# A change to a kernel

A Trainium2 kernel in raw Bass for eight cores. Each change is traced through the code before it is run; then its result is given, and at the end why.

## The inputs

From the reference program:

~~~python
kernel_name = 'mk_adj_preln_d1_adj_r2_325dd4'
~~~

The reference program's inputs, by name, type and shape, before any split over the cores:

~~~text
x: float32 [128, 120, 512]
adj: float32 [120, 120]
L0_gnn_W1: float32 [512, 128]
L0_gnn_b1: float32 [128]
L0_gnn_W2: float32 [128, 512]
L0_gnn_b2: float32 [512]
L0_gnn_g_w: float32 [128, 120]
L0_gnn_g_b: float32 [128]
L0_gnn_th_w: float32 [128, 120]
L0_gnn_th_b: float32 [128]
L0_gnn_ph_w: float32 [128, 120]
L0_gnn_ph_b: float32 [128]
L0_gnn_wo_w: float32 [120, 128]
L0_gnn_wo_b: float32 [120]
L0_gnn_bn_gamma: float32 [120]
L0_gnn_bn_beta: float32 [120]
L0_gnn_bn_mean: float32 [120]
L0_gnn_bn_var: float32 [120]
~~~

## The kernel

This version passes the check below. Parts that the changes do not touch are left out, as marked.

~~~python
import itertools
from contextlib import ExitStack
import numpy as np
import concourse.bass as bass
from concourse import mybir
from concourse.alu_op_type import AluOpType as ALU
F32, F32R = mybir.dt.float32, mybir.dt.float32r
ACT = mybir.ActivationFunctionType
AX = mybir.AxisListType.X
# ... lines 10 to 15 stand in the diff
STEPS = N - 2
FACTORS = 7
LEAF = 15
LEAF_AT = LEAF + 1
SWEEP_AT = LEAF_AT + 24
SLOTS = 12
SCHEDULE = (("Lk X2", "S", "rS", "A1", "Ln dp", "", "", "c", "cL c2", "Lmax e2", "t3 rE", "dlt"),
            ("", "", "", "", "den", "", "", "rden", "ns", "o", "nf f o2", "thr X1 rc2"))
LATE = ("Lk", "X2")
LATE_FROM = 52
SWEEPS = 48
TRIED_FIRST, TRIED, TRIED_LAST = 10, 16, 8
TRIED_MOST = max(TRIED_FIRST, TRIED, TRIED_LAST)
REFINE, LEAF_REFINE = (1, 3), 2
RUN = 15
RUNS = N // RUN
EPS = 2.0 ** -24
LN_EPS = 1e-5
BN_EPS = 1e-5
def shape_constants():
    p = np.arange(P)[:, None]
    n = np.arange(N)[None, :]
    parts = {
        "ident": p == np.arange(P)[None, :],
        "ones": np.ones((P, P)),
# ... lines 41 to 54 left out
class Chain:
    def __init__(self, engine, sem):
        self.engine, self.sem, self.n = engine, sem, 0
# ... lines 58 to 60 left out
    def wait(self, back=0):
        if self.n > back:
            self.engine.wait_ge(self.sem, self.n - back)
    def link(self, ins):
        self.mark(ins)
        self.wait()
# ... lines 67 to 70 left out
def gnn_block(nc, x, adj, W1, b1, W2, b2, g_w, g_b, th_w, th_b, ph_w, ph_b, wo_w, wo_b,
              bn_gamma, bn_beta, bn_mean, bn_var, consts, out):
    _, at = shape_constants()
    with ExitStack() as ctx:
# ... lines 75 to 78 left out
        def sem(name):
            return ctx.enter_context(nc.semaphore(name))
        bank = [ctx.enter_context(nc.psum_tensor(f"bank{i}", [P, 512], F32)) for i in range(8)]
# ... lines 82 to 84 left out
        ident, ones, above = (const(k) for k in ("ident", "ones", "above"))
        last, index, row_no, frac, spread, tiny = (
            const(k) for k in ("last", "index", "row", "frac", "spread", "tiny"))
        w1_sb = sb("w1_sb", P, DC, HID)
        w2_sb = sb("w2_sb", P, D)
        b2_row = sb("b2_row", 1, D)
        b2_all = sb("b2_all", P, D)
        b1_col = sb("b1_col", P, 1)
        gwb = sb("gwb", P, N1)
        thb = sb("thb", P, N1)
        phb = sb("phb", P, N1)
        wo_sb = sb("wo_sb", P, HID)
        bn = sb("bn", P, 8)
        bnw = sb("bnw", P, 8)
        woS = sb("woS", P, HID)
# ... lines 100 to 102 left out
        id1 = sb("id1", P, N1)
# ... lines 104 to 109 left out
        F = sb("F", P, 3 * (STEPS + 2) + 1)
# ... lines 111 to 167 left out
        PP = sb("PP", P, RUN + 1, 2 * RUNS)
        rP = sb("rP", P, RUN + 1, 2 * RUNS)
# ... lines 170 to 183 left out
        Y = sb("Y", P, BATCH * HID)
        yb = sb("yb", P, 2, HID)
# ... lines 186 to 194 left out
        w2H = sbr("w2H", P, D)
        w2L = sbr("w2L", P, D)
        fw = sb("fw", P, 3, HID)
        fwH = sbr("fwH", P, 3, HID)
        fwL = sbr("fwL", P, 3, HID)
# ... lines 200 to 216 left out
        s_setv = sem("setup_on_dve")
        s_ls = sem("leaf_sign_ready")
        s_bn = sem("batch_norm_ready")
# ... lines 220 to 231 left out
        s_xms = sem("x_factor_ready")
        s_colp = sem("column_half_updated")
        s_col = sem("column_updated")
        s_pg = sem("p_ready")
        s_qg = sem("q_ready")
        s_row = sem("update_rows")
        s_xrow = sem("update_x_rows")
        s_rx = sem("x_rows_copied")
        s_Aq = sem("matrix_half_updated")
        s_A = sem("matrix_updated")
        s_end = sem("first_entry")
        s_T = sem("tridiagonal_row_ready_and_spread")
        s_V = sem("reflectors_ready")
        s_G = sem("reflector_dots")
        s_L = sem("reflector_factor_ready")
        s_pw = sem("power_product")
        s_pc = sem("power_copied")
        s_Q = sem("transform_ready")
        s_lw = sem("leaf_square_ready")
        s_lr = sem("leaf_root_ready")
        s_leaf = sem("leaf_step")
        s_lm = sem("leaf_entry_before_last_ready")
        s_ld = sem("leaf_entries_multiplied")
        s_dp = sem("leaf_mean_ready")
# ... lines 256 to 261 stand in the diff
        s_lp = sem("sweeps_joined_on_dve")
        s_lq = sem("sweeps_joined_on_pe")
        s_tb = sem("leaf_results_turned_and_spread")
        s_lam = sem("largest_eigenvalue_spread")
        s_ind = sem("shifts_compared")
        s_cs = sem("shifts_counted")
        s_xl = [sem("x_loaded_0"), sem("x_loaded_1")]
        s_ysum = sem("row_sum_ready")
        s_ymean = sem("row_mean_ready")
        s_yrelu = sem("relu_ready")
        s_ysq = sem("square_sum_ready")
        s_yrstd = sem("rstd_ready")
        s_ytr = sem("relu_transposed")
        s_yev = sem("relu_transpose_copied")
        s_ymm = sem("first_product")
        s_pool = sem("pool_step")
        s_act = sem("act_step")
        s_fold = sem("folded_weights_ready")
        s_fp = sem("weights_turned_and_copied")
        s_ur = sem("vectors_turned_and_multiplied")
        s_hmm = sem("h_product")
        s_h = sem("h_ready")
        s_yb = sem("first_product_fetched")
        s_omm = sem("out_product")
# ... lines 286 to 320 left out
        def _(sp):
            sp.dma_start(A0[0:N, :], adj).then_inc(s_adj, 16)
            sp.dma_start(C[:, :], consts).then_inc(s_adj, 16)
            for i, v in enumerate((bn_gamma, bn_beta, bn_mean, bn_var, wo_b)):
                sp.dma_start(bn[0:N, i:i + 1], column(v, N)).then_inc(s_w, 16)
            sp.dma_start(b1_col[:, :], column(b1, HID)).then_inc(s_w, 16)
            for t, w, b in ((gwb, g_w, g_b), (thb, th_w, th_b), (phb, ph_w, ph_b)):
                sp.dma_start(t[:, 0:N], w).then_inc(s_w, 16)
                sp.dma_start(t[:, N:N1], column(b, HID)).then_inc(s_w, 16)
            sp.dma_start(wo_sb[0:N, :], wo_w).then_inc(s_w, 16)
            sp.dma_start(w1_sb[:, :, :], W1.rearrange("(c p) h -> p c h", p=P)).then_inc(s_w, 16)
            sp.dma_start(w2_sb[:, :], W2).then_inc(s_w, 16)
            sp.dma_start(b2_row[:, :], b2.rearrange("(o d) -> o d", o=1)).then_inc(s_w, 16)
# ... lines 334 to 342 left out
            for b in range(2, BATCH):
# ... lines 344 to 353 left out
            for b in range(2, BATCH):
                store(b - 2, b % 2)
                load_res(b, b % 2, True)
            for par in range(2):
                store(BATCH - 2 + par, par)
            for par in range(2):
                sp.wait_ge(s_st[par], 16 * (BATCH // 2))
        @block.vector
        def _(dve):
# ... lines 363 to 381 left out
            ch.mark(dve.tensor_copy(unit, ident[0:N, 0:N - 1][:, ::-1]))
            ch.mark(dve.tensor_reduce(col[0:N, 0:1], A, AX, ALU.add))
            ch.link(TT(L1[0:N, :], A, ident[0:N, 0:N], ALU.mult))
            ch.link(dve.tensor_reduce(col[0:N, 1:2], L1[0:N, :], AX, ALU.add))
            ch.link(TT(col[0:N, 2:3], col[0:N, 0:1], col[0:N, 1:2], ALU.subtract))
# ... lines 387 to 389 left out
            TS(L2[0:N, :], ident[0:N, 0:N], col[0:N, 7:8], None, ALU.mult).then_inc(s_setv, 1)
            ch.link(STT(out=L1[0:N, :], in0=ident[0:N, 0:N], scalar=col[0:N, 3:4], in1=A,
# ... lines 392 to 397 left out
            ch.link(TT(LQ[0:N, 0:N], bank[1][0:N, 0:N], LQ[0:N, 0:N], ALU.add))
            A1 = LQ[0:N, 0:N]
            ch.link(STT(out=A1, in0=A1, scalar=0.5, in1=ident[0:N, 0:N], op0=ALU.mult, op1=ALU.subtract))
# ... lines 401 to 602 left out
                pick = by_row(count, n, K)
                ch.mark(STT(out=Q, in0=Q, scalar=-1e25, in1=pick, op0=ALU.max, op1=ALU.mult))
                yield
                ch.mark(STT(out=B, in0=B, scalar=-1e25, in1=pick, op0=ALU.max, op1=ALU.mult))
                yield
                ch.wait(back=1)
                ch.mark(dve.tensor_reduce(dn, Q, AX, ALU.add))
                yield
                ch.wait(back=1)
                ch.mark(dve.tensor_reduce(up, B, AX, ALU.add))
                yield
                ch.mark(TS(al, a, lam, None, ALU.subtract))
                yield
                ch.wait(back=1)
                ch.mark(dve.reciprocal(ev[:, 4, 0:n - 1], dn[:, 0:n - 1]))
                yield
                ch.mark(dve.reciprocal(ev[:, 3, 1:n], up[:, 1:n]))
                yield
            def runs_begin():
                ch.mark(dve.tensor_copy(NE[:, 0, :], nE2[:, 0:N]))
                ch.mark(dve.tensor_copy(NE[:, 1, 1:N], nE2[:, 1:N][:, ::-1]))
                ch.mark(dve.memset(NE[:, 1, 0:1], 0.0))
                ch.mark(dve.memset(ZZ[:, 0:2, :, :], 0.0))
                ch.mark(dve.memset(RR[:, :, 0:1], 1.0))
# ... lines 627 to 633 stand in the diff
                    return t.rearrange("p g (b i) -> p (g b) i", i=RUN)[:, :, i].unsqueeze(2).broadcast_to([P, 2 * RUNS, 2])
                ch.mark(TT(zs_[:, 0, :, :], ZZ[:, 0, :, :], at_(NE, 0), ALU.mult))
                for i in range(RUN):
                    if i == 0:
                        ch.wait(back=1)
                    else:
                        ch.wait()
                    ch.mark(TT(zt[:, :, :], ZZ[:, i + 1, :, :], at_(DD, i), ALU.mult))
                    if i + 1 < RUN:
                        ch.mark(TT(zs_[:, (i + 1) % 2, :, :], ZZ[:, i + 1, :, :], at_(NE, i + 1), ALU.mult))
                    ch.wait(back=1 if i + 1 < RUN else 0)
                    ch.mark(TT(ZZ[:, i + 2, :, :], zt[:, :, :], zs_[:, i % 2, :, :], ALU.add))
                ch.wait()
                ends = ZZ[:, RUN:RUN + 2, :, :].rearrange("p i (g b) v -> p i g b v", g=2)
                ch.mark(dve.reciprocal(rr[:, :], ends[:, 0, :, 0, 0]))
                ch.wait()
                ch.mark(STT(out=RR[:, :, 1], in0=rr[:, :], scalar=1e30, in1=ends[:, 1, :, 0, 0], op0=ALU.min, op1=ALU.mult))
                ch.wait()
                for b in range(1, RUNS - 1):
                    ch.mark(TT(ry[:, 0, :, :], ends[:, :, :, b, 0], RR[:, :, b].unsqueeze(1).broadcast_to([P, 2, 2]), ALU.mult))
                    ch.wait()
                    ch.mark(TT(ry[:, 1, :, :], ry[:, 0, :, :], ends[:, :, :, b, 1], ALU.add))
                    ch.wait()
                    ch.mark(dve.reciprocal(rr[:, :], ry[:, 1, 0, :]))
                    ch.wait()
                    ch.mark(STT(out=RR[:, :, b + 1], in0=rr[:, :], scalar=1e30, in1=ry[:, 1, 1, :], op0=ALU.min, op1=ALU.mult))
                    ch.wait()
# ... lines 661 to 667 stand in the diff
                def run_view(v):
                    return v.rearrange("p (b i) -> p b i", i=RUN)
                up, dn, ru, rd = (ev[:, i, 0:N] for i in range(1, 5))
                for g, q, r in ((0, dn, rd), (1, up[:, ::-1], ru[:, ::-1])):
                    ch.mark(STT(out=run_view(q), in0=side(rP, g, 0), scalar=1e25, in1=side(PP, g, 1), op0=ALU.min, op1=ALU.mult))
                    ch.mark(STT(out=run_view(r), in0=side(rP, g, 1), scalar=1e25, in1=side(PP, g, 0), op0=ALU.min, op1=ALU.mult))
            def twisted(ch, n, e, an, refine, al, ends_too):
                _, up, dn, ru, rd, z = (ev[:, i, 0:n] for i in range(6))
                ch.wait()
                gam, oh2 = ev[:, 6, 0:n], ev[:, 7, 0:n]
                cum = ev[:, 6, 1:n + 1]
                gs, yt, yb, Pd, Pu = (XB[:, i, 0:n] for i in range(5))
                FD, FU = XB[:, 5, 1:n + 1], XB[:, 6, 0:n]
                if ends_too:
                    ch.mark(dve.reciprocal(rd[:, n - 1:n], dn[:, n - 1:n]))
                    yield
                    ch.mark(dve.reciprocal(ru[:, 0:1], up[:, 0:1]))
                    yield
                ch.mark(TT(gam, dn, up, ALU.add))
                yield
                ch.wait()
                ch.mark(TT(gs, gam, al, ALU.subtract))
                yield
                ch.wait()
# ... lines 692 to 901 left out
            def begin_part(k, i):
                if (k, i) >= held[0] and next(begin, None) == "turn":
                    turns.append(k if i < 2 else k + 1)
                    held[0] = turns[-1], SLOTS - 3
# ... lines 906 to 974 left out
                did("S", dve.tensor_reduce(S, L0, AX, ALU.add))
            lc = Chain(dve, s_leaf)
            begin, held = leaf_begin(), [(LEAF_AT, SLOTS // 2)]
# ... lines 978 to 1056 left out
            ch.link(TT(TR[0:1, 1:1 + STEPS], TR[0:1, 1:1 + STEPS], xy[0:1, :], ALU.mult))
# ... lines 1058 to 1061 left out
            TT(V[0:N, :], ident[0:N, 1:N - 1][:, ::-1], V[0:N, :], ALU.subtract).then_inc(s_V, 1)
            dve.wait_ge(s_T, 2)
            ch.link(dve.tensor_copy(T[:, :], bank[3][:, 0:2 * N + 1]))
            VV = bank[2][0:STEPS, 0:STEPS]
            dve.wait_ge(s_G, 1)
            ch.link(TT(VL[0:STEPS, :], VV, ident[0:STEPS, 0:STEPS], ALU.mult))
            ch.link(dve.tensor_reduce(dg[0:STEPS, 0:1], VL[0:STEPS, :], AX, ALU.add))
            ch.link(dve.reciprocal(dg[0:STEPS, 1:2], dg[0:STEPS, 0:1]))
            ch.link(TS(dg[0:STEPS, 2:3], dg[0:STEPS, 1:2], -2.0, None, ALU.mult))
# ... lines 1071 to 1087 left out
            def leaf_signs():
# ... lines 1089 to 1300 left out
                lc.wait()
                lc.mark(TS(fac, fac, -1.0, None, ALU.add))
                yield
                lc.wait()
                lc.mark(TS(fac, fac, nz, 1.0, ALU.mult, ALU.add))
                yield
                lc.wait()
                dve.tensor_tensor(lf[:, 500:501], sgnS, fac, ALU.mult).then_inc(s_ls, 1)
                yield
            beside = itertools.chain(late_sweeps(), leaf_signs())
            for _ in bisect(ch, 2, N, a, e, an, bank[2][:, 0:1]):
                next(beside, None)
            for _ in beside:
                pass
            runs_begin()
            is_low, is_high, centre, quarter, reach_, step_, middle, move, below_ = (bi[:, i:i + 1] for i in range(14, 23))
            ch.mark(TT(is_high, is_high, is_low, ALU.subtract))
            ch.mark(TS(quarter, w, 0.25, None, ALU.mult))
            ch.mark(STT(out=centre, in0=w, scalar=0.5, in1=lo, op0=ALU.mult, op1=ALU.add))
            ch.wait(back=2)
            ch.mark(TS(is_low, is_high, 0.5, None, ALU.mult))
            ch.wait()
            ch.mark(STT(out=lam, in0=is_low, scalar=w, in1=centre, op0=ALU.mult, op1=ALU.add))
            ch.mark(TT(is_high, is_high, is_high, ALU.mult))
# ... lines 1325 to 1331 stand in the diff
            ch.wait()
            ch.mark(TS(negative, ev[:, 2, 0:N], 0.0, None, ALU.is_lt))
            ch.mark(TT(reach_, reach_, reach_, ALU.mult))
            ch.wait(back=1)
            ch.link(dve.tensor_reduce(below_, negative, AX, ALU.add))
            ch.link(TS(below_, below_, row_no, None, ALU.is_le))
            ch.link(TS(below_, below_, -2.0, 1.0, ALU.mult, ALU.add))
            ch.mark(STT(out=middle, in0=below_, scalar=step_, in1=centre, op0=ALU.mult, op1=ALU.add))
            for _ in twisted(ch, N, e, an, REFINE[0], DD[:, 0, :], False):
                pass
            ch.link(TT(move, lam, middle, ALU.subtract))
# ... lines 1343 to 1349 stand in the diff
            dve.wait_ge(s_setv, 5)
            dve.wait_ge(s_ls, 2)
            in_half = {}
            def done(name, ins):
                ch.mark(ins)
                in_half[name] = ch.n
            def need(*names):
                dve.wait_ge(s_v, max(in_half[name] for name in names))
            ch.wait()
            done("gaps", TS(dAB, dAB, lam, None, ALU.subtract))
            done("masses", dve.tensor_reduce(sgn[:, 0:8], al.rearrange("p (c i) -> p c i", i=LEAF), AX, ALU.add))
            done("ends_A", TT(zAB[:, 0, :], ec[:, 0:7, LEAF - 1], zc[:, 0:7, LEAF - 2], ALU.mult))
            need("gaps")
            done("rgaps", dve.reciprocal(dAB, dAB))
            done("ends_B", TT(zAB[:, 1, :], eN[:, 1:8, 0], zc[:, 1:8, 1], ALU.mult))
            need("masses")
            done("mass", dve.tensor_tensor_scan(sgn[:, 8:16], sgn[:, 0:8], sgn[:, 0:8], 0.0, ALU.add, ALU.bypass))
            done("turned", TT(cz, cz, zc[:, 1:8, 0], ALU.mult))
            need("rgaps", "ends_B")
            done("ends", TT(zAB, zAB, dAB, ALU.mult))
            need("mass")
            done("inA", TS(ia[:, 0, :], sgn[:, 8:15], half, None, ALU.is_gt))
            need("turned")
            done("sum", TT(cz, cz, zc[:, 0:7, LEAF - 1], ALU.add))
# ... lines 1374 to 1421 left out
            TS(dgs[0:N, :], ident[0:N, 0:N], t0[0:N], None, ALU.mult).then_inc(s_setv, 1)
            dve.wait_ge(s_ur, 4)
            STT(out=uiT[0:N, :], in0=bank[2][0:N, 0:N], scalar=t0[0:N], in1=ident[0:N, 0:N], op0=ALU.mult,
# ... lines 1425 to 1428 left out
            ch.mark(dve.tensor_copy(fw[0:N1, 2, 0:N], bank[5][0:N1, 0:N]))
            ch.mark(dve.tensor_copy(woU[:, :], bank[5][:, 128:128 + N]))
            ch.wait(back=1)
            ch.mark(upper(fwH[0:N1, 2, 0:N], fw[0:N1, 2, 0:N]))
            ch.wait()
            lower(fwL[0:N1, 2, 0:N], fw[0:N1, 2, 0:N], fwH[0:N1, 2, 0:N]).then_inc(s_fold, 1)
            def keep_out(b, par):
# ... lines 1436 to 1438 left out
                TT(outA[0:N, :], bank[1][0:N, :], b2_all[0:N, :], ALU.add).then_inc(s_o, 1)
# ... lines 1440 to 1442 left out
                upper(outH[0:N1, par, :], outA[0:N1, :]).then_inc(s_oh, 1)
# ... lines 1444 to 1446 left out
            def lower_psi_g(b, par):
                dve.wait_ge(s_ps, b + 1)
                lower(psiL[0:N1, par, :], bank[2][0:N1, 0:HALF], psiH[0:N1, par, :]).then_inc(s_psl, 1)
# ... lines 1450 to 1499 left out
            for b in range(1, BATCH - 1):
                turn(b, b % 2)
            turn(BATCH - 1, 1, more=False)
            sums(BATCH - 1, 1)
            lower_probs(BATCH - 1, 1)
            residual(BATCH - 1, 1)
        @block.scalar
        def _(act):
            RX = bank[6], bank[1]
            def p_term(k):
# ... lines 1510 to 1513 left out
                act.activation(RPS[0:n, k % 2, 0:n], bank[0][0:n, 0:n], ACT.Copy,
                               scale=F[0:n, 3 * k + 3:3 * k + 4]).then_inc(s_rx, 1)
            def x_term(k):
# ... lines 1517 to 1519 left out
                act.activation(RXS[0:n, k % 2, 0:n], RX[k % 2][0:n, 0:n], ACT.Copy,
                               scale=qg[0:n, k:k + 1]).then_inc(s_rx, 1)
# ... lines 1522 to 1524 left out
            def leaf_sign(s):
                act.wait_ge(s_leaf, t3_done[s])
                act.activation(sd, t3, ACT.Sign, bias=tiny[0:1])
            def leaf_root(s):
                act.wait_ge(s_lw, s + 1)
                act.activation(root, dlt, ACT.Sqrt, scale=dlt, bias=e2).then_inc(s_lr, 1)
            def leaf_entries(s):
                act.wait_ge(s_lb, 2 * s + 1)
                act.activation(d_m, dlt, ACT.Identity, scale=2.0, bias=d_l).then_inc(s_lm, 1)
                act.activation(e2s, e2, ACT.Copy, scale=EPS ** -2)
                act.wait_ge(s_lm, s + 1)
                act.activation(dd, d_m, ACT.Abs, scale=d_l).then_inc(s_ld, 1)
            for k in range(STEPS):
                act.wait_ge(s_dx, k + 1)
                act.activation(sq[0:N - 1 - k, k:k + 1], bank[3][0:N - 1 - k, 3:4], ACT.Sqrt,
                               scale=4.0).then_inc(s_sq, 1)
# ... lines 1541 to 1555 left out
            act.activation(VT[0:STEPS, :], bank[6][0:STEPS, 0:N][:, ::-1], ACT.Copy)
            act.activation(WT[0:STEPS, :], bank[6][0:STEPS, 0:N], ACT.Copy).then_inc(s_pc, 1)
            act.wait_ge(s_pw, 2)
            act.activation(PT[0:STEPS, 0, :], bank[2][0:STEPS, 128:128 + STEPS], ACT.Copy).then_inc(s_pc, 1)
            for j in range(FACTORS):
                act.wait_ge(s_pw, j + 3)
                if j < FACTORS - 1:
                    act.activation(WT[0:STEPS, :], bank[6][0:STEPS, 0:N], ACT.Copy)
                    act.activation(PW[0:STEPS, 1 - j % 2, :], bank[2][0:STEPS, 0:STEPS], ACT.Copy)
                    act.activation(PT[0:STEPS, 1 - j % 2, :], bank[2][0:STEPS, 128:128 + STEPS],
                                   ACT.Copy).then_inc(s_pc, 1)
                else:
                    act.activation(WT[0:STEPS, :], bank[6][0:STEPS, 0:N][:, ::-1], ACT.Copy,
                                   scale=dg[0:STEPS, 2:3]).then_inc(s_pc, 1)
            act.wait_ge(s_pw, FACTORS + 3)
            act.activation(QT[0:N, :], bank[5][0:N, 0:N], ACT.Copy).then_inc(s_Q, 1)
# ... lines 1572 to 1575 left out
            def row_sum(b, par):
# ... lines 1577 to 1579 left out
                act.activation(scr[0:N, :], xin[0:N, par, :], ACT.Copy,
                               accum_out=st[0:N, par, 0:1]).then_inc(s_ysum, 1)
            def relu_squares(b, par):
# ... lines 1583 to 1585 left out
                act.activation(rl[0:N, par, :], xin[0:N, par, :], ACT.Relu,
                               bias=st[0:N, par, 1:2]).then_inc(s_yrelu, 1)
                act.wait_ge(s_ysum, b + 1)
                if b >= 2:
                    act.wait_ge(s_pool, b + POOL0 - 1)
                act.activation(scr[0:N, :], xin[0:N, par, :], ACT.Square, bias=st[0:N, par, 1:2],
                               accum_out=st[0:N, par, 2:3]).then_inc(s_ysq, 1)
            def keep_relu_t(b, par):
                act.wait_ge(s_ytr, b + 1)
                if b >= 2:
                    act.wait_ge(s_ymm, b - 1)
                act.activation(rlT[:, par, :, :], bank[7][:, 0:DC * N].rearrange("p (c n) -> p c n", c=DC),
                               ACT.Copy).then_inc(s_yev, 1)
            def keep_first(b, par):
                act.wait_ge(s_ymm, b + 1)
                act.wait_ge(s_yrstd, b + 1)
                act.activation(Y[0:N, b * HID:(b + 1) * HID], bank[1][0:N, 0:HID], ACT.Copy,
                               scale=st[0:N, par, 5:6]).then_inc(s_act, 1)
            def ln_turn(k, par):
                if 0 <= k < BATCH:
                    keep_first(k, par)
                if k + 3 < BATCH:
                    row_sum(k + 3, 1 - par)
                if -2 <= k < BATCH - 2:
# ... lines 1610 to 1627 stand in the diff
            act.activation(Yt[0:N, :], bank[1][0:N, 0:N], ACT.Copy).then_inc(s_ur, 1)
            act.wait_ge(s_ur, 3)
            act.activation(UR[0:N, :], bank[2][0:N, 0:N], ACT.Copy).then_inc(s_ur, 1)
            def stage1(b, par):
                act.wait_ge(s_hmm, b + 1)
                if b >= 2:
                    act.wait_ge(s_omm, b - 1)
                act.activation(hTH[:, par, :], bank[1][:, 0:N], ACT.Relu, bias=b1_col[:, :])
                act.activation(hT[:, par, :], bank[1][:, 0:N], ACT.Relu, bias=b1_col[:, :]).then_inc(s_h, 1)
            def stage1b(b, par):
                act.wait_ge(s_psmm, b + 1)
                if b >= 2:
                    act.wait_ge(s_fmm, b - 1)
                act.activation(psiH[0:N1, par, :], bank[2][0:N1, 0:HALF], ACT.Copy).then_inc(s_ps, 1)
                act.wait_ge(s_gtmm, b + 1)
                if b >= 2:
                    act.wait_ge(s_fin, b - 1)
                act.activation(gTH[:, par, :, :], bank[3][:, 0:2 * N].rearrange("p (m n) -> p m n", m=2),
                               ACT.Copy).then_inc(s_gt, 1)
            def softmax(b, par):
                if b >= 1:
                    act.wait_ge(s_pn, 2 * b)
                    act.wait_ge(s_rs, b)
                for c in range(DC):
                    if c % 2 == 0:
                        act.wait_ge(s_mx, 2 * b + c // 2 + 1)
                    act.activation(pr[:, c, :], bank[4 + c // 2][:, HALF * (c % 2):HALF * (c % 2 + 1)],
                                   ACT.Exp, bias=nmax[:, par, c:c + 1],
                                   accum_out=ssum[:, par, c:c + 1]).then_inc(s_exp, 1)
            def stage2(b, par):
                if b >= 1:
                    act.wait_ge(s_fin, b)
                for m in range(2):
                    act.wait_ge(s_ptmm, 2 * b + m + 1)
                    act.activation(prH[:, m, :], bank[6 + m][:, :], ACT.Copy).then_inc(s_pt, 1)
# ... lines 1663 to 1671 left out
            for b in range(1, BATCH - 1):
                turn(b, b % 2)
            turn(BATCH - 1, 1, more=False)
            stage2(BATCH - 1, 1)
        @block.gpsimd
        def _(pool):
# ... lines 1678 to 1713 left out
                if s < SWEEPS and not second:
                    pool.wait_ge(s_dp, s + 1)
                    pool.wait_ge(s_lb, 2 * s)
                    pool.tensor_tensor(d_l, dp, base, ALU.add).then_inc(s_lb, 1)
                elif s < SWEEPS:
                    pool.wait_ge(s_ns, s + 1)
                    pool.wait_ge(s_lb, 2 * s + 1)
                    pool.tensor_tensor(base, base, ns, ALU.subtract).then_inc(s_lb, 1)
            x_factor(0)
            for k in range(STEPS):
                c = slice(k, k + 1)
                m = N - 1 - k
                if k >= 1:
                    update(k - 1)
                pool.wait_ge(s_sb, k + 1)
                pool.wait_ge(s_rv, k + 1)
                pool.tensor_tensor(gam[0:m, c], SB[0:m, c], rv[0:m, c], ALU.mult).then_inc(s_gr, 1)
                pool.wait_ge(s_gr, 2 * k + 1)
                pool.tensor_tensor(gr[0:m, c], gam[0:m, c], rv[0:m, c], ALU.mult).then_inc(s_gr, 1)
                if k >= SWEEP_AT:
                    leaf_entry(k - SWEEP_AT)
            update(STEPS - 1)
            for half_sweep in range(STEPS - SWEEP_AT, 2 * SWEEPS):
                leaf_entry(half_sweep)
# ... lines 1738 to 1743 stand in the diff
                    pool.wait_ge(s_ysq, b - 1)
                pool.tensor_tensor(st[0:N, par, 1:2], st[0:N, par, 0:1], bi[0:N, 9:10],
                                   ALU.mult).then_inc(s_ymean, 1)
# ... lines 1747 to 1761 stand in the diff
            pool.wait_ge(s_bn, 1)
# ... lines 1763 to 1772 stand in the diff
                    pool.wait_ge(s_ptmm, 2 * b)
                for c in range(0, DC, DC // 2):
                    half_ = slice(c, c + DC // 2)
                    pool.tensor_tensor(prn[:, half_, :], pr[:, half_, :],
                                       rsum[:, par, half_].unsqueeze(2).broadcast_to([P, DC // 2, HALF]),
                                       ALU.mult).then_inc(s_pn, 1)
            def fetch(b, par):
                pool.wait_ge(s_act, b + 1)
                if b >= 2:
                    pool.wait_ge(s_hmm, b - 1)
                pool.tensor_copy(yb[0:N, par, :], Y[0:N, b * HID:(b + 1) * HID]).then_inc(s_yb, 1)
            def lower_out(b, par):
                pool.wait_ge(s_oh, b + 1)
                pool.tensor_tensor(outL[0:N1, par, :], outA[0:N1, :], outH[0:N1, par, :].bitcast(F32),
                                   ALU.subtract).then_inc(s_ol, 1)
            fetch(0, 0)
            fetch(1, 1)
            lower_out(0, 0)
            fetch(2, 0)
            lower_out(1, 1)
            normalise(0, 0)
            for b in range(2, BATCH - 2):
                fetch(b + 1, (b + 1) % 2)
                lower_out(b, b % 2)
                normalise(b - 1, (b - 1) % 2)
            fetch(BATCH - 1, 1)
            for b in (BATCH - 2, BATCH - 1):
                lower_out(b, b % 2)
                normalise(b - 1, (b - 1) % 2)
            normalise(BATCH - 1, 1)
        @block.tensor
        def _(pe):
# ... lines 1805 to 1807 left out
            mm(bank[0][0:N, 0:1], A0[0:N, :], ones[0:N, 0:1], start=True, stop=True).then_inc(s_setp, 1)
            pe.wait_ge(s_setv, 2)
            mm(bank[0][0:N, 0:N], ones[0:N, 0:N], L2[0:N, :], start=True, stop=True).then_inc(s_setp, 1)
            pe.wait_ge(s_setv, 3)
            pe.transpose(bank[1][0:N, 0:N], LQ[0:N, 0:N], ident[0:N, 0:N]).then_inc(s_setp, 1)
# ... lines 1813 to 1815 left out
            def count_shifts(call, n, to):
                pe.wait_ge(s_ind, call)
                mm(to[0:n], CC[0:N, 0:n], ones[0:N, 0:1], start=True, stop=True).then_inc(s_cs, 1)
            def spread_leaf():
                pe.wait_ge(s_lt, 2)
                mm(turned[:, 16:16 + 2 * LEAF + 1], ones[0:1, :], LR[0:1, :], start=True, stop=True).then_inc(s_lt, 1)
            def turn_leaf():
                pe.wait_ge(s_setv, 4)
                for i in range(3):
                    l_ = pe.transpose(turned[0:1, 64 + 16 * i:64 + 16 * i + LEAF], lv[0:LEAF, i:i + 1],
                                      ident[0:LEAF, 0:LEAF])
                l_.then_inc(s_tb, 1)
            def rows(k):
# ... lines 1829 to 1832 left out
                mm(bank[0][0:n, 0:n], spread(F[0:n, 3 * k + 4:3 * k + 5], n), ident[0:n, 0:n], start=True,
                   stop=True).then_inc(s_row, 1)
            def x_rows(k):
# ... lines 1836 to 1838 left out
                mm(RX[k % 2][0:n, 0:n], spread(F[0:n, 3 * k + 3:3 * k + 4], n), ident[0:n, 0:n], start=True,
                   stop=True).then_inc(s_xrow, 1)
            for k in range(STEPS):
# ... lines 1842 to 1854 left out
                if k == LEAF_AT - 1:
                    mm(turned[0:1, 0:1], LQ[0:N, N - 1:N], ident[0:N, N - 1:N], start=True, stop=True).then_inc(s_lt, 1)
# ... lines 1857 to 1864 left out
                mm(bank[5][0:m, k:k + 1], spread(cols[0:m, k:k + 1] if k >= 1 else LQ[0:m, m - 1:m], m), ident[0:m, m - 1:m], start=True,
# ... lines 1866 to 1868 left out
            mm(bank[3][0:1, 16:17], LQ[0:N, N - 1:N], ident[0:N, N - 1:N], start=True, stop=True).then_inc(s_end, 1)
            pe.wait_ge(s_T, 1)
            mm(bank[3][:, 0:2 * N + 1], ones[0:1, :], TR[0:1, :], start=True, stop=True).then_inc(s_T, 1)
            pe.wait_ge(s_V, 1)
            pe.transpose(bank[6][0:STEPS, 0:N], V[0:N, :], ident[0:N, 0:N]).then_inc(s_pw, 1)
            mm(bank[2][0:STEPS, 0:STEPS], V[0:N, :], V[0:N, :], start=True, stop=True).then_inc(s_G, 1)
            def reflectors():
                pe.wait_ge(s_L, 1)
                pe.transpose(bank[2][0:STEPS, 128:128 + STEPS], PW[0:STEPS, 0, :],
                             ident[0:STEPS, 0:STEPS]).then_inc(s_pw, 1)
# ... lines 1879 to 1887 left out
                mm(bank[5][0:N, 0:N], ident[0:N, 0:N], ident[0:N, 0:N], start=True, stop=False)
                mm(bank[5][0:N, 0:N], VT[0:STEPS, :], WT[0:STEPS, :], start=False, stop=True).then_inc(s_pw, 1)
            def transposes(b, par):
# ... lines 1891 to 1893 left out
                for c in range(DC):
                    last_ = pe.transpose(bank[7][:, c * N:(c + 1) * N], rl[0:N, par, c * P:(c + 1) * P],
                                         ident[0:N, 0:N])
                last_.then_inc(s_ytr, 1)
            def first_begin(b, par):
                pe.wait_ge(s_yev, b + 1)
                if b >= 1:
                    pe.wait_ge(s_act, b)
                for c in range(DC // 2):
                    mm(bank[1][0:N, 0:HID], rlT[:, par, c, :], w1_sb[:, c, :], start=c == 0, stop=False,
                       skip_group_check=True)
            def first_end(b, par):
                for c in range(DC // 2, DC):
                    last_ = mm(bank[1][0:N, 0:HID], rlT[:, par, c, :], w1_sb[:, c, :], start=False,
                               stop=c == DC - 1, skip_group_check=True)
                last_.then_inc(s_ymm, 1)
            def turn_sweeps():
                pe.wait_ge(s_Q, 1)
                pe.wait_ge(s_rec, 16)
                for i in range(2):
                    pe.transpose(bank[5][0:LEAF, 64 * i:64 * i + SWEEPS], RS[0:SWEEPS, 16 * i:16 * i + LEAF],
                                 ident[0:SWEEPS, 0:SWEEPS])
                pe.wait_ge(s_lp, 1)
                mm(bank[6][0:LEAF, 0:3 * (SWEEPS + 1)], ones[0:1, 0:LEAF],
                   RW[0:1, 1:4, :].rearrange("o g s -> o (g s)"), start=True, stop=True).then_inc(s_lq, 1)
            def join_sweeps():
                for g in range(4):
                    pe.wait_ge(s_lp, g + 2)
                    mm(bank[5][0:LEAF, 128:129], ones[0:LEAF, 0:LEAF],
                       PK[0:LEAF, 5, (g + 1) * SWEEPS // 4:(g + 1) * SWEEPS // 4 + 1], start=True, stop=True).then_inc(s_lq, 1)
                pe.wait_ge(s_lp, 6)
                mm(bank[3][0:1, 0:SWEEPS], ones[0:LEAF, 0:1], PK[0:LEAF, 3, 0:SWEEPS], start=True, stop=True)
                for i, v in enumerate((0, 1, 3)):
                    l_ = pe.transpose(bank[3][0:1, 64 + 16 * i:64 + 16 * i + LEAF], PC[0:LEAF, v:v + 1],
                                      ident[0:LEAF, 0:LEAF])
                l_.then_inc(s_lq, 1)
# ... lines 1930 to 1935 stand in the diff
            transposes(0, 0)
            transposes(1, 1)
            join_sweeps()
            pe.wait_ge(s_w1, 1)
# ... lines 1940 to 1945 stand in the diff
                    first_begin(k + 1, (k + 1) % 2)
# ... lines 1947 to 1959 stand in the diff
            pe.wait_ge(s_ur, 2)
            mm(bank[2][0:N, 0:N], Yt[0:N, :], QT[0:N, :], start=True, stop=True).then_inc(s_ur, 1)
            pe.wait_ge(s_setv, 6)
            pe.wait_ge(s_ur, 4)
            mm(bank[1][0:N, 0:N], UR[0:N, :], dgs[0:N, :], start=True, stop=True).then_inc(s_setp, 1)
            pe.wait_ge(s_setv, 7)
            pe.wait_ge(s_fold, 1)
            mm(bank[5][0:N1, 0:N], id1[0:N, :], uiT[0:N, :], start=True, stop=True)
            mm(bank[5][:, 128:128 + N], woS[0:N, :], uiT[0:N, :], start=True, stop=True).then_inc(s_setp, 1)
            pe.wait_ge(s_setv, 8)
            def parts(to, a, b, start=True, stop=True):
                for i, (p, q) in enumerate(((0, 0), (1, 0), (0, 1))):
                    l_ = mm(to, a[p], b[q], start=start and i == 0, stop=stop and i == 2)
                return l_
            def h_of(b, par):
                if b >= 1:
                    pe.wait_ge(s_o, b)
                pe.wait_ge(s_yb, b + 1)
                mm(bank[1][:, 0:N], yb[0:N, par, :], U[0:N, :], start=True, stop=True).then_inc(s_hmm, 1)
            def out_of(b, par):
                pe.wait_ge(s_hl, b + 1)
                parts(bank[1][0:N, :], (hTH[:, par, :], hTL[:, par, :]), (w2H[:, :], w2L[:, :])).then_inc(s_omm, 1)
            def phi_g(b, par):
                pe.wait_ge(s_oh, b + 1)
                if b == 0:
                    pe.wait_ge(s_fold, 2)
# ... lines 1986 to 1988 left out
                oh_, ol_ = outH[0:N1, par, :], outL[0:N1, par, :]
                wh = [fwH[0:N1, i, :] for i in range(2)]
                wl = [fwL[0:N1, i, :] for i in range(2)]
# ... lines 1992 to 1998 left out
            def psi_gt(b, par):
                pe.wait_ge(s_ph, b + 1)
                mm(bank[2][0:N1, 0:HALF], thb[:, :], phP[:, par, :], start=True, stop=True).then_inc(s_psmm, 1)
# ... lines 2002 to 2006 left out
            def scores(b, par):
# ... lines 2008 to 2010 left out
                for c in range(DC):
                    cs_ = slice(c * P, (c + 1) * P)
                    l_ = parts(bank[4 + c // 2][:, HALF * (c % 2):HALF * (c % 2 + 1)],
                               (outH[0:N1, par, cs_], outL[0:N1, par, cs_]),
                               (psiH[0:N1, par, :], psiL[0:N1, par, :]))
                l_.then_inc(s_fmm, 1)
            def turn_probs(b, par):
                if b >= 1:
                    pe.wait_ge(s_ptl, 2 * b)
                for h in range(2):
                    pe.wait_ge(s_pn, 2 * b + h + 1)
                    for m in range(2):
                        for c in range(h * DC // 2, (h + 1) * DC // 2):
                            l_ = pe.transpose(bank[6 + m][:, c * P:(c + 1) * P],
                                              prn[:, c, m * P:(m + 1) * P], ident[:, :])
                        if h == 1:
                            l_.then_inc(s_ptmm, 1)
            def final_a(b, par):
                if b >= 1:
                    pe.wait_ge(s_res, b)
                parts(bank[0][0:N, :], (fwH[0:N1, 2, 0:N], fwL[0:N1, 2, 0:N]),
                      (outH[0:N1, par, :], outL[0:N1, par, :]), stop=False).then_inc(s_fa, 1)
# ... lines 2033 to 2056 left out
            for b in range(1, BATCH - 1):
                turn(b, b % 2)
            turn(BATCH - 1, 1, more=False)
            final_a(BATCH - 1, 1)
            turn_probs(BATCH - 1, 1)
            final_b(BATCH - 1, 1)
# ... lines 2063 to 2065 left out
def kernel(**inputs):
# ... lines 2067 to 2072 left out
    for name in _INS:
# ... lines 2074 to 2076 left out
        shape = (BATCH, N, D) if name == "x" else a.shape
# ... lines 2078 to 2081 left out
    args.append(nc.dram_tensor("out_0_dram", (BATCH, N, D), _mybir.dt.float32, kind="ExternalOutput").ap())
    gnn_block(nc, *args)
    x_all = arrays["in_x_dram"]
    in_maps = [{**arrays, "in_x_dram": _np.ascontiguousarray(x_all[c * BATCH:(c + 1) * BATCH])} for c in range(CORES)]
    r = _run(nc, in_maps, core_ids=list(range(CORES)))
    return _np.concatenate([r.results[c]["out_0_dram"] for c in range(CORES)], axis=0)
~~~

## The check

Each version is built for the chip and then run in the instruction-level simulator with its race detector on. The run must end, and the outputs must be finite and agree with the reference within bounds. A version can fail by a data race, a semaphore race, a deadlock, NaN or inf, wrong values, a read of memory that it has not written, or a refusal by the build. The simulator fills memory that was never written with NaN and refuses most reads of bytes that still belong to an earlier tile.

## Change 1, to the kernel above

~~~diff
--- before.py
+++ after.py
@@ -10,6 +10,7 @@
 P = 128
 N, D, HID, CORES = 120, 512, 128, 8
 BATCH = 128 // CORES
+HELD = BATCH - 3
 N1 = N + 1
 DC = D // P
 HALF = D // 2
@@ -256,6 +257,7 @@
         s_ns = sem("leaf_shift_ready")
         s_lb = sem("leaf_entry_ready")
         s_begin = sem("leaf_begin_step")
+        s_near = sem("last_factorisation_done")
         s_lt = sem("leaf_row_ready_and_spread")
         s_rd = sem("sweeps_done")
         s_rec = sem("sweeps_turned")
@@ -627,7 +629,7 @@
                 ch.wait()
                 ch.mark(dve.memset(ZZ[:, 1, :, 0:1], 1.0))
                 ch.mark(dve.memset(ZZ[:, 0, :, 1:2].rearrange("p (g b) v -> p g b v", g=2)[:, :, 1:RUNS, :], 1.0))
-            def factors(a):
+            def factors(a, held):
                 ch.mark(TS(DD[:, 0, :], a, lam, None, ALU.subtract))
                 ch.mark(TS(DD[:, 1, :], a[:, ::-1], lam, None, ALU.subtract))
                 def at_(t, i):
@@ -661,7 +663,12 @@
                 by_run = RR[:, :, :].rearrange("p g b -> p (g b)").unsqueeze(1).broadcast_to([P, RUN + 1, 2 * RUNS])
                 ch.link(TT(PP[:, :, :], ZZ[:, 1:RUN + 2, :, 0], by_run, ALU.mult))
                 ch.link(STT(out=PP[:, :, :], in0=PP[:, :, :], scalar=0.0, in1=ZZ[:, 1:RUN + 2, :, 1], op0=ALU.add, op1=ALU.add))
-                ch.link(TS(rP[:, :, :], PP[:, :, :], 1e-37, None, ALU.add))
+                guarded = TS(rP[:, :, :], PP[:, :, :], 1e-37, None, ALU.add)
+                if held:
+                    ch.link(guarded)
+                else:
+                    guarded.then_inc(s_near, 1)
+                    dve.wait_ge(s_near, 1)
                 ch.link(dve.reciprocal(rP[:, :, :], rP[:, :, :]))
                 def side(t, g, lo_):
                     return t[:, lo_:lo_ + RUN, g * RUNS:(g + 1) * RUNS].rearrange("p i b -> p b i")
@@ -1325,7 +1332,7 @@
             ch.wait()
             ch.mark(STT(out=reach_, in0=is_high, scalar=1.0, in1=quarter, op0=ALU.add, op1=ALU.mult))
             ch.mark(STT(out=step_, in0=is_high, scalar=-1.0, in1=quarter, op0=ALU.add, op1=ALU.mult))
-            factors(a)
+            factors(a, True)
             dve.wait_ge(s_tb, 2)
             dve.tensor_copy(sgn[0:N, 120:121], bank[3][0:N, 0:1]).then_inc(s_ls, 1)
             negative = rP.rearrange("p i b -> p (i b)")[:, 0:N]
@@ -1343,7 +1350,7 @@
             ch.link(TT(below_, move, move, ALU.mult))
             ch.link(STT(out=move, in0=below_, scalar=reach_, in1=move, op0=ALU.is_le, op1=ALU.mult))
             ch.link(TT(lam, move, middle, ALU.add))
-            factors(a)
+            factors(a, False)
             for _ in twisted(ch, N, e, an, REFINE[1], DD[:, 0, :], False):
                 pass
             TS(half, t0, 0.5, None, ALU.mult).then_inc(s_setv, 1)
@@ -1610,18 +1617,22 @@
                     keep_relu_t(k + 2, par)
                 if k + 3 < BATCH:
                     relu_squares(k + 3, 1 - par)
+            def fold():
+                act.wait_ge(s_fp, 1)
+                act.activation(fw[0:N1, 0:2, :], bank[3][0:N1, 0:2 * HID].rearrange("p (g h) -> p g h", g=2), ACT.Copy)
+                act.activation(fwH[0:N1, 0:2, :], bank[3][0:N1, 0:2 * HID].rearrange("p (g h) -> p g h", g=2), ACT.Copy)
+                act.activation(b2_all[:, :], bank[4][:, :], ACT.Copy)
+                act.activation(w2H[:, :], w2_sb[:, :], ACT.Copy)
+                act.wait_ge(s_bn, 4)
+                act.activation(woS[0:N, :], wo_sb[0:N, :], ACT.Copy, scale=bnw[0:N, 1:2])
+                act.activation(id1[0:N, 0:N], ident[0:N, 0:N], ACT.Copy)
+                act.activation(id1[0:N, N:N1], bnw[0:N, 3:4], ACT.Identity, scale=bnw[0:N, 1:2],
+                               bias=bn[0:N, 1:2]).then_inc(s_fp, 1)
             for k in range(-3, BATCH):
+                if k + 3 == HELD:
+                    fold()
+                    act.wait_ge(s_near, 1)
                 ln_turn(k, k % 2)
-            act.wait_ge(s_fp, 1)
-            act.activation(fw[0:N1, 0:2, :], bank[3][0:N1, 0:2 * HID].rearrange("p (g h) -> p g h", g=2), ACT.Copy)
-            act.activation(fwH[0:N1, 0:2, :], bank[3][0:N1, 0:2 * HID].rearrange("p (g h) -> p g h", g=2), ACT.Copy)
-            act.activation(b2_all[:, :], bank[4][:, :], ACT.Copy)
-            act.activation(w2H[:, :], w2_sb[:, :], ACT.Copy)
-            act.wait_ge(s_bn, 4)
-            act.activation(woS[0:N, :], wo_sb[0:N, :], ACT.Copy, scale=bnw[0:N, 1:2])
-            act.activation(id1[0:N, 0:N], ident[0:N, 0:N], ACT.Copy)
-            act.activation(id1[0:N, N:N1], bnw[0:N, 3:4], ACT.Identity, scale=bnw[0:N, 1:2],
-                           bias=bn[0:N, 1:2]).then_inc(s_fp, 1)
             act.wait_ge(s_setv, 5)
             act.activation(bi[:, 7:8], bi[:, 3:4], ACT.Sqrt).then_inc(s_setup, 1)
             act.wait_ge(s_ur, 1)
@@ -1738,6 +1749,11 @@
             pool.wait_ge(s_w, 16 * WEIGHTS)
             pool.tensor_scalar(w1_sb[:, :, :], w1_sb[:, :, :], float(D) ** 0.5, 1.0, ALU.mult,
                                ALU.mult).then_inc(s_w1, 1)
+            def fold():
+                pool.wait_ge(s_fp, 2)
+                pool.tensor_tensor(w2L[:, :], w2_sb[:, :], w2H[:, :].bitcast(F32), ALU.subtract)
+                pool.tensor_tensor(fwL[0:N1, 0:2, :], fw[0:N1, 0:2, :], fwH[0:N1, 0:2, :].bitcast(F32),
+                                   ALU.subtract).then_inc(s_fold, 1)
             def ln(b, par):
                 pool.wait_ge(s_ysum, b + 1)
                 if b >= 2:
@@ -1747,15 +1763,13 @@
                 pool.wait_ge(s_ysq, b + 1)
                 pool.tensor_tensor(st[0:N, par, 3:4], st[0:N, par, 2:3], bi[0:N, 10:11],
                                    ALU.add).then_inc(s_pool, 1)
+                if b == HELD - 1:
+                    fold()
                 pool.wait_ge(s_pool, b + POOL0 + 1)
                 if b >= 2:
                     pool.wait_ge(s_act, b - 1)
                 pool.tensor_tensor(st[0:N, par, 5:6], st[0:N, par, 3:4], bi[0:N, 8:9],
                                    ALU.pow).then_inc(s_yrstd, 1)
-            ln(0, 0)
-            ln(1, 1)
-            for b in range(2, BATCH):
-                ln(b, b % 2)
             gamma, mean, var, bias = (bn[0:N, i:i + 1] for i in (0, 2, 3, 4))
             pool.tensor_tensor(bnw[0:N, 0:1], var, bi[0:N, 13:14], ALU.add).then_inc(s_bn, 1)
             pool.tensor_tensor(bnw[0:N, 3:4], bias, mean, ALU.subtract).then_inc(s_bn, 1)
@@ -1763,10 +1777,10 @@
             pool.tensor_tensor(bnw[0:N, 2:3], bnw[0:N, 0:1], bi[0:N, 8:9], ALU.pow).then_inc(s_bn, 1)
             pool.wait_ge(s_bn, 3)
             pool.tensor_tensor(bnw[0:N, 1:2], bnw[0:N, 2:3], gamma, ALU.mult).then_inc(s_bn, 1)
-            pool.wait_ge(s_fp, 2)
-            pool.tensor_tensor(w2L[:, :], w2_sb[:, :], w2H[:, :].bitcast(F32), ALU.subtract)
-            pool.tensor_tensor(fwL[0:N1, 0:2, :], fw[0:N1, 0:2, :], fwH[0:N1, 0:2, :].bitcast(F32),
-                               ALU.subtract).then_inc(s_fold, 1)
+            ln(0, 0)
+            ln(1, 1)
+            for b in range(2, BATCH):
+                ln(b, b % 2)
             def normalise(b, par):
                 pool.wait_ge(s_rs, b + 1)
                 if b >= 1:
@@ -1930,6 +1944,11 @@
             def spread_sign():
                 pe.wait_ge(s_ls, 1)
                 mm(bank[3][0:N, 0:1], ones[0:1, 0:N], lf[0:1, 500:501], start=True, stop=True).then_inc(s_tb, 1)
+            def fold_begin():
+                pe.wait_ge(s_ls, 2)
+                pe.transpose(bank[3][0:N1, 0:HID], gwb[:, :], ident[:, :])
+                pe.transpose(bank[3][0:N1, HID:2 * HID], phb[:, :], ident[:, :])
+                mm(bank[4][:, :], ones[0:1, :], b2_row[0:1, :], start=True, stop=True).then_inc(s_fp, 1)
             reflectors()
             count_shifts(2, N, bank[2][:, 0:1])
             turn_sweeps()
@@ -1940,6 +1959,8 @@
             first_begin(0, 0)
             first_end(0, 0)
             for k in range(BATCH):
+                if k == HELD - 3:
+                    fold_begin()
                 if k + 2 < BATCH:
                     transposes(k + 2, k % 2)
                 if k + 1 < BATCH:
@@ -1947,13 +1968,9 @@
                     first_end(k + 1, (k + 1) % 2)
                 if k == 4:
                     spread_sign()
-            pe.wait_ge(s_ls, 2)
-            pe.wait_ge(s_act, BATCH)
-            pe.transpose(bank[3][0:N1, 0:HID], gwb[:, :], ident[:, :])
-            pe.transpose(bank[3][0:N1, HID:2 * HID], phb[:, :], ident[:, :])
-            mm(bank[4][:, :], ones[0:1, :], b2_row[0:1, :], start=True, stop=True).then_inc(s_fp, 1)
             pe.wait_ge(s_fp, 2)
             z, lam = ev[0:N, 5, 0:N], bi[0:N, 5:6]
+            pe.wait_ge(s_act, BATCH)
             pe.wait_ge(s_setv, 5)
             pe.transpose(bank[1][0:N, 0:N], z, ident[0:N, 0:N]).then_inc(s_ur, 1)
             mm(bank[7][:, 0:1], last[0:N, :], lam, start=True, stop=True).then_inc(s_lam, 1)
~~~

### Trace

1. The hunks, in the diff's order.
   - `HELD = BATCH - 3`, which is 13 for `BATCH` = 16.
   - New semaphore `s_near`.
   - `factors` takes `held`. With False, the write of `rP` increments `s_near` instead of the chain's semaphore.
   - The two calls become `factors(a, True)` and `factors(a, False)`.
   - ACT: the weight fold (banks 3 and 4 to `fw`, `fwH`, `b2_all`; also `w2H`, `woS`, `id1`) moves inside the turn loop, followed by a wait on `s_near`.
   - Pool: `fold()` (`w2L`, `fwL`) is called inside `ln(12)`. The `bnw` chain moves ahead of `ln(0, 0)`.
   - PE: `fold_begin` (banks 3 and 4) moves to loop trip k = 10. The wait `s_act` ≥ 16 moves behind `s_fp` ≥ 2.

2. `factors(a, False)` on DVE. The preceding `STT` into `PP` is linked, so it is marked and waited for. Then `guarded.then_inc(s_near, 1)` and `dve.wait_ge(s_near, 1)` precede the reciprocal of `rP`. Does the chain lose count? `Chain.n` simply does not grow for this instruction, and its semaphore does not either. The reciprocal's `ch.link` waits for `n` as usual. `done` records `ch.n` at run time, and the `need` waits use those records. Closed: `s_near` is raised once, and both its waits ask for 1.

3. ACT's trips. The loop runs k = -3 to 15, and `k + 3 == HELD` holds at k = 10 only.
   - k = -3: `row_sum(0)`, `relu_squares(0)`.
   - k = 9: `keep_first(9)`, `row_sum(12)`, `keep_relu_t(11)`, `relu_squares(12)`.
   - k = 10: `fold()`, the wait on `s_near`, then `keep_first(10)`, `row_sum(13)`, `keep_relu_t(12)`, `relu_squares(13)`.
   - k = 15: `keep_first(15)`.

4. Does PE reach `fold_begin` without anything that ACT does after its fold? At k = 9 PE issues `transposes(11)`, needing the relu of batch 11 (ACT's k = 8). It then issues `first_begin(10)`, needing `s_yev` ≥ 11 (`keep_relu_t(10)`, ACT's k = 8) and `s_act` ≥ 10 (`keep_first(9)`, ACT's k = 9). All are issued before ACT's fold. The head of `transposes` is left out, but batch 11 must at most free buffers of batches 9 and 10, which ACT has handled by then. At k = 10 the first thing is `pe.wait_ge(s_ls, 2)`.

5. Who raises `s_ls` to 2? `leaf_signs` gives 1. The DVE copy out of `bank[3][0:N, 0:1]` after `dve.wait_ge(s_tb, 2)` gives 2. `s_tb` gets 1 from `turn_leaf` and 1 from `spread_sign`, issued by PE at k = 4, well before k = 10. `spread_sign` waits for `s_ls` ≥ 1, which comes from the leaf work after `join_sweeps`. Closed: no cycle through DVE.

6. Does `s_near` close a cycle? After the `s_ls` copy, DVE runs `negative`, `twisted`, the update of `lam` and the second `factors`. The printed lines wait only on DVE's own chain. PE, stalled in `first_begin(11)` for `s_act` ≥ 11, needs ACT's `keep_first(10)`, which needs `s_near`, which needs DVE alone. The first printed later wait of DVE on another engine comes after `s_near` has been raised. Part of `twisted` is left out, but its printed style is the chain only.

7. Pool's trips. `ln(12)` waits for `s_ysum` ≥ 13 (ACT k = 9), raises `s_ymean` to 13, waits for `s_ysq` ≥ 13 (`relu_squares(12)`, also k = 9), adds, then calls `fold()` and waits for `s_fp` ≥ 2. ACT's fold raises it once `s_fp` is 1 and `s_bn` is 4. Would `s_bn` be stuck behind the `ln` calls? The diff puts all four increments ahead of `ln(0, 0)`, so it is 4 long before. Pool's delayed `s_yrstd` for batch 12 is first needed by `keep_first(12)` at k = 12. `ln(13)` waits for `s_ysum` ≥ 14 from ACT after the fold. `relu_squares(13)` asks for `s_pool` ≥ 12 + POOL0, given by `ln(11)`. Closed, no deadlock.

8. Inputs of the moved `bnw` chain. `bn` arrives on `s_w`, and `pool.wait_ge(s_w, 16 * WEIGHTS)` stands just before. The constants `bi[.., 13:14]` and `bi[.., 8:9]` were formerly read after sixteen `ln` calls. Could their writes now be unordered? The writes are among lines left out. `ln(0)` reads `bi[.., 9:10]` after a wait on `s_ysum` alone and `bi[.., 10:11]` after `s_ysq`, while column 8 was read after `s_pool` ≥ POOL0 + 1. Pool has by now passed every `s_gr`, `s_dp` and `s_ns` wait of the factorisation and 48 sweeps, so a setup write would be old. No printed line shows an unordered one, and none proves the order. This stays a small residual risk.

9. Inside that chain the order is unchanged: two increments, wait 1, `pow` of `bnw` column 0, wait 3, multiply. The Trainium skill's PSUM page makes the GpSimd queue strict FIFO, but its GPSIMD page warns that one Pool instruction does not hold back the next across cores. Could wait 1 be met by the other product, `bnw` column 3? Each core handles its instructions in order, and an instruction completes only when all eight cores are done, so the second cannot complete first. Closed.

10. PSUM. `fold_begin` writes bank 3 after `s_ls` ≥ 2, so DVE's copy out of bank 3 has completed. It no longer waits for `s_act` ≥ 16, but `keep_first` reads bank 1 and `keep_relu_t` reads bank 7. Banks 3 and 4 appear in no printed `ln_turn` line. The next printed writer of bank 1 outside the turns is the transpose of `z`, which still follows `pe.wait_ge(s_act, BATCH)`. The group of batch 10 in bank 1 ended with `first_end(10)`. ACT reads both only after `s_fp` ≥ 1, raised by the last of PE's three instructions, and matmuls complete in program order.

11. Readiness of the fold's SBUF inputs. PE's `gwb`, `phb` and `b2_row` are covered by `pe.wait_ge(s_w1, 1)` before the loop, since Pool raises `s_w1` after its wait on `s_w`. ACT's `w2_sb`, `wo_sb` and `bn` follow through `s_fp`. `bnw` follows through `s_bn` ≥ 4. Pool's `w2H`, `fw` and `fwH` follow through `s_fp` ≥ 2, attached to ACT's last fold instruction on a strict FIFO queue. No destination is named by `row_sum`, `relu_squares` or `keep_relu_t`.

12. `s_fp`: PE raises it to 1, and ACT to 2 only after waiting for 1. `s_fold`: Pool's increment meets PE's wait for 1. DVE's comes after the bank 5 product that PE issues behind that wait, so the two increments stay ordered.

13. Weighing. No fault was found in the counts, the banks or the readiness of data. The riskiest new access is PE's earlier write of bank 3, closed by `pe.wait_ge(s_ls, 2)`. The riskiest new wait is Pool's `s_fp` ≥ 2 inside `ln(12)`, closed by the `bnw` chain having moved ahead of `ln(0, 0)`. The remaining doubt is the unprinted setup of `bi` columns 8 and 13. The forecast is a pass.

Verdict before the run: it passes the check (chance of passing: 88 in 100).

### Result

The version passed the check. It also gave the right result on a Trainium2 chip.

## Why change 1 passed

A near version failed with a data race:

~~~text
PsumBankConflict: PSUM bank conflict (core 0): PE WRITE(bank1) and the earlier Activation READ(bank1) both use PSUM bank 1, partitions 0-31, and nothing orders them: the earlier instruction is Activation instruction #704 and engine PE is only synchronized with Activation instructions through #703.
Prior Instruction I-11444 : ACT Activation wait:S[rstd_ready]>=16 out=[dt.float32@Y_set+1920:[[2048, 120], [1, 128]]] in=[dt.float32@bank1_set:[[512, 120], [1, 128]], 0, dt.float32@st_set+13:[[16, 120], [1, 1]], 0] func=ActivationFunctionType.Copy  update:S[act_step]++1
[cut]
~~~

From that version to this one:

~~~diff
--- before.py
+++ after.py
@@ -1971,4 +1971,5 @@
             pe.wait_ge(s_fp, 2)
             z, lam = ev[0:N, 5, 0:N], bi[0:N, 5:6]
+            pe.wait_ge(s_act, BATCH)
             pe.wait_ge(s_setv, 5)
             pe.transpose(bank[1][0:N, 0:N], z, ident[0:N, 0:N]).then_inc(s_ur, 1)
~~~

The easiest place to break was PSUM bank 1. `pe.transpose(bank[1][0:N, 0:N], z, ...)` overwrites the bank from which ACT's `keep_first(15)` reads its product. In the kernel before the change, `pe.wait_ge(s_act, BATCH)` preceded `fold_begin`'s work. ACT's part of the fold, and so its `s_fp` increment, also came after the whole turn loop.

The change runs the fold at k = 10 on both engines. `s_fp` ≥ 2 now shows only that ACT has passed its fold, which all six calls from `keep_first(10)` to `keep_first(15)` follow. PE's own wait in `first_begin(15)` covers those up to `keep_first(14)`, so only `keep_first(15)` is left uncovered. `s_setv` ≥ 5 comes from DVE and does not stand for the read of bank 1 by `keep_first(15)`. The line kept between them, `pe.wait_ge(s_act, BATCH)`, waits for all 16 increments of `s_act`.

The near version lacks just that line. Its message pairs a PE write of bank 1 with ACT instruction #704, I-11444. That read waits for `rstd_ready` ≥ 16 and writes `Y_set+1920` = 15 · 128, so it is `keep_first(15)`. PE was ordered only through #703, likely `keep_first(14)`, by the wait in `first_begin(15)`. The message does not name the PE instruction; likely it is the transpose of `z`. The rule that two engines may not use one bank and quadrant unordered is in the message and in the Trainium skill's PSUM page.

The trace in hindsight. The forecast was right. Step 10 decided it: the transpose of `z` "still follows `pe.wait_ge(s_act, BATCH)`". The near run confirms that this line is needed. Step 13 nevertheless ranked bank 3 as the riskiest new access and left bank 1 out.

Step 2 is false in "records `ch.n` at run time": `in_half[name] = ch.n` is a Python count taken while the program is built. Its conclusion stands.

Step 8 left the setup of `bi` columns 8 and 13 open because those lines are left out; the pass settles that the simulator saw no unordered or unwritten read there. Step 6 rested partly on the unprinted lines of `twisted`; the run ended, so no cycle arose. The chip's right result is one further run, not proof of order.

To carry over. When a block is moved earlier on one engine, list what its completion semaphore used to imply about that engine's later work, and check that the next writer of each shared PSUM bank is still ordered after the last reader.
